# A change to a kernel

A Trainium2 kernel in raw Bass. Each change is traced through the code before it is run; then its result is given, and at the end why.

## The inputs

From the reference program:

~~~python
kernel_name = 'mk_gnn_ffn_d2_gnn_r8_4d6b20'
~~~

The reference program's inputs, by name, type and shape:

~~~text
x: float32 [1250, 512]
src: int32 [21250]
dst: int32 [21250]
L0_gnn_W: float32 [512, 512]
L0_gnn_b: float32 [512]
L0_gnn_gamma: float32 [512]
L0_gnn_beta: float32 [512]
L0_ffn_Wq: float32 [512, 1024]
L0_ffn_bq: float32 [1024]
L0_ffn_keys: float32 [8, 2, 256, 64]
L0_ffn_w_down: float32 [65536, 512]
L0_ffn_w_up: float32 [65536, 512]
L1_gnn_W: float32 [512, 512]
L1_gnn_b: float32 [512]
L1_ffn_W: float32 [8, 512, 512]
~~~

## The kernel

This version passes the check below. Parts that the changes do not touch are left out, as marked.

~~~python
from contextlib import ExitStack
import numpy as np
import concourse.bass as bass
from concourse import mybir
F32 = mybir.dt.float32
F16 = mybir.dt.float16
I32 = mybir.dt.int32
I16 = mybir.dt.int16
U32 = mybir.dt.uint32
ALU = mybir.AluOpType
ACT = mybir.ActivationFunctionType
AX = mybir.AxisListType
P = 128
N = 1250
D = 512
E = 21250
NT = -(-N // P)
# ... lines 18 to 20 left out
H = 8
NK = 256
HK = H * 8
# ... lines 24 to 34 left out
CODES = NT * WIN
# ... lines 36 to 43 left out
HALVES = {9 + i: (i // 2, i % 2) for i in range(2 * EARLY)}
PART_AFTER = {w: p for w, (p, half) in HALVES.items() if half}
# ... lines 46 to 53 left out
GS = 2
SHARES = 2
NG = HK // GS
RING = 10
SPARE = P - LAST
HELD = -(-LAST // SPARE)
WIDTH = -(-HK // (HELD + 1))
OWN = HELD * WIDTH
GUESTS = HK - OWN
NG_LAST = OWN // GS
GROUPS = (NT - 1) * NG + NG_LAST
# ... lines 65 to 69 left out
LATE_AT = XR - PER_ROUND
MOST = (NPAD + BINS * (P - 1)) // P
FIRST_ROUND = 1
ROUNDS = FIRST_ROUND + -(-(MOST - EARLY_TILES) // PER_ROUND)
FEWEST = FIRST_ROUND + -(-(NT - EARLY_TILES) // PER_ROUND)
SLOTS = EARLY_TILES + (ROUNDS - FIRST_ROUND) * PER_ROUND
PLACES = BINS * NT + PER_ROUND
BATCHES = [(0, 4), (4, 7), (7, NT)]
SCALES_AFTER = {4: 0, 7: 1}
PLACED_AFTER = {5: 0}
CLEARS = -(-PLACES * ROW // NPAD)
WIDE = [(0, 512), (512, 512), (1024, NPAD - 1024)]
NU = NT
class Places:
# ... lines 84 to 90 stand in the diff
        self.finds = [s + s_lag + m_lag + 1 for s in scores]
        self.sums, self.best, self.place, self.codes = sums, sums + 1, sums + 2, sums + 3
        self.match, self.rows, self.index, self.exps, self.softmax = sums + 4, sums + 5, sums + 6, sums + 5, sums + 11
# ... lines 94 to 100 stand in the diff
GATHER, GATHERED, WEIGHT, WEIGHTED = 18, 20, 25, 27
SECOND = Places(-28, -23, -21, -18, 2, [-16, -12, -8, -4], 4, [2 * h - 8 for h in range(H)], 3, 2, 14)
def at_search(i, g):
    return [(i + a, FINAL if i + a == NT - 1 else (None, FIRST, SECOND, STEADY)[min(i + a, 3)], g - NG * (a - 1)) for a in (1, 2, 3) if i + a < NT and (a < 3 or i + a > 2)]
def groups_of(i):
    return NG if i < NT - 1 else NG_LAST
class AfterTile:
    def __init__(self, i):
        self.add, self.flip, self.stats, self.root, self.copy, self.inv = (9, 10, 10, 11, 12, 14) if i < NT - 1 else (8, 9, 9, 10, 11, 12)
        self.times = [14, 15, 16, 17] if i < NT - 1 else [12, 12, 13, 13]
        self.keep = 20 if i < NT - 1 else 14
UNIT_TILES = [(0, 1), (2, 3), (4, 5), (6, 7), (8, 9)]
PAIRED = 4
TWO_BANKS = (PAIRED - 1) * NU + 4
UNIT_MM, UNIT_ADD, WIDEN = {}, {}, {}
for p_ in range(PAIRED):
    step_, add_ = (5, 6) if p_ < PAIRED - 1 else (3, 4)
    for u_ in range(NU):
        m_ = (2 * p_ + 2) * NG + 22 + step_ * u_
# ... lines 120 to 122 left out
SCALED = {(2 * PAIRED) * NG + 28 + 3 * u_: u_ for u_ in range(NU)}
BEGUN = {(NT - 1) * NG + 23 + u_: u_ for u_ in range(3)}
for q_ in range(3):
    WIDEN[(NT - 1) * NG + (15, 19, 21)[q_]] = 3 * PAIRED + q_
# ... lines 127 to 138 left out
def lay_out(nc, ctx, k):
    def sb(name, cols, dt=F32, rows=P):
        return ctx.enter_context(nc.sbuf_tensor(name, [rows, cols], dt))
# ... lines 142 to 238 left out
    k.deg = sb("deg", 3 * NT)
    k.dsq = sb("dsq", 3 * NT)
# ... lines 241 to 256 left out
    k.best = sb("best", HK)
# ... lines 258 to 265 left out
    k.sm = sb("sm", HK)
    k.ex = k.sm
    k.ssum = sb("ssum", 2 * H)
    k.prob = sb("prob", 2 * HK)
    k.inner = sb("inner", HK)
# ... lines 271 to 298 left out
    def ps(name, cols, dt=F32):
        return ctx.enter_context(nc.psum_tensor(name, [P, cols], dt))
# ... lines 301 to 310 left out
    k.slot = [k.big[:, s * 1024:(s + 1) * 1024] for s in range(16)]
    k.slot += [k.AT[:, NT * NPAD // 2 + s * 1024:NT * NPAD // 2 + (s + 1) * 1024] for s in range(RING * GS - 16)]
    k.few = k.AT[:, 0:NT * NPAD // 2].bitcast(I16)
    k.few0 = k.wide[:, 0:NPAD // 2].bitcast(I16)
    k.Y = [banks[2], banks[5]]
    k.O = [k.tr[0][:, :], k.tr[1][:, :]]
    k.Yh = [banks[3], banks[4], banks[5], banks[1]]
# ... lines 318 to 324 left out
def program(nc, x_d, xt_d, src_d, dst_d, w0t_d, par_d, wq_d, keys_d, wdu_d, w1_d, b1_d, we_d, out_d):
    k = Net()
    with ExitStack() as ctx:
        k.nc = nc
        lay_out(nc, ctx, k)
        def sem(name):
            return ctx.enter_context(nc.semaphore(name))
# ... lines 332 to 379 left out
        k.dego_ready = sem("dego_ready")
        k.degosq_ready = sem("degosq_ready")
# ... lines 382 to 401 left out
        k.y_kept = sem("y_kept")
        k.sc_ready = sem("sc_ready")
# ... lines 404 to 406 left out
        k.y_hosted = sem("y_hosted")
# ... lines 408 to 429 left out
        k.exp_in = sem("exp_in")
        k.exp_done = sem("exp_done")
        k.prob_ready = sem("prob_ready")
        k.inner_ready = sem("inner_ready")
# ... lines 434 to 459 left out
        k.landed = [ctx.enter_context(nc.semaphore(f"landed{r}")) for r in range(RING)]
# ... lines 461 to 479 left out
def sync_program(sp, k):
    sp.wait_ge(k.edges_pre, 1)
    full, even = (NS - 1) * SPAN, EVEN * SPAN
    for c, d in enumerate((k.dst_d, k.src_d)):
        cols = slice(c * SPAN, (c + 1) * SPAN)
        sp.dma_start(k.ei[0:EVEN, cols], d[0:even].rearrange("(q n) -> q n", n=SPAN)).then_inc(k.edges_in, 16)
    for c, d in enumerate((k.dst_d, k.src_d)):
        cols = slice(c * SPAN, (c + 1) * SPAN)
# ... lines 488 to 515 left out
    sp.wait_ge(k.grp_done, GROUPS + RING)
# ... lines 517 to 531 left out
    landed = sp.snap(rounds * 16)
# ... lines 533 to 537 left out
    for r in range(XR):
        sp.wait_ge(k.stored[r], 16 if r < LATE_AT else landed)
        sp.sem_inc(k.finished, 1)
def pool_program(pool, k):
# ... lines 542 to 584 left out
    for t in range(NT):
# ... lines 586 to 589 left out
        pool.tensor_tensor(loops(t), loops(t), k.ident[:, :], ALU.subtract)
# ... lines 591 to 596 left out
    for i in range(NT):
        if i == 0:
            pool.wait_ge(k.cleared, 16 * CLEARS)
        for g in range(groups_of(i)):
            if g == 0:
                pool.wait_ge(k.idx_ready, i + SHARES if i else 1)
            if i == 0 and g and g % (NG // SHARES) == 0:
                pool.wait_ge(k.idx_ready, g // (NG // SHARES) + 1)
            n = i * NG + g
            r = n % RING
            pool.wait_ge(k.grp_done, n + 1)
            for s in range(GS):
                j = g * GS + s
                pool.indirect_dma_start(
                    out=k.slot[r * GS + s], out_offset=None, in_=k.wdu_d,
                    in_offset=bass.IndirectOffsetOnAxis(ap=k.idx[i % 2][:, j:j + 1], axis=0),
                ).then_inc(k.landed[r], 16)
# ... lines 614 to 642 left out
    pool.tensor_scalar(k.zxv[:, :, D + 2:ROW], k.ids.unsqueeze(2), -1.0, ID0, ALU.mult, ALU.add)
# ... lines 644 to 649 left out
    def store(m, r):
        pool.wait_ge(k.x4_done, m + 1)
        pool.sem_inc(k.x4_seen, 1)
# ... lines 653 to 673 left out
def column(eng, k, value, most):
    return k.nc.s_assert_within(eng.snap(value), 0, most,
                                skip_runtime_bounds_check_because="low <= row < NS, the looped row at most FIXED after it")
def XW_BANK(k, t):
    return k.banks[(3, 4, 5, 2)[t % 4]]
def act_program(act, k):
# ... lines 680 to 682 left out
    act.activation(k.iotaX, k.iotai[:, 0:P].unsqueeze(2).to_broadcast([P, P, BLOCK]), copy).then_inc(k.iota_ready, 1)
# ... lines 684 to 693 left out
    act.activation(k.wmean, k.banks[2], copy, scale=1.0 / D).then_inc(k.wmean_ready, 1)
# ... lines 695 to 701 left out
    def keep_xw(t):
# ... lines 703 to 705 left out
        else:
            act.activation(xw(t), XW_BANK(k, t), copy, scale=k.comb[:, t:t + 1]).then_inc(k.xw_ready, 1)
    def scale_early():
        act.wait_ge(k.coef_ready, 1)
        act.drain()
        for t in range(LATE):
            act.activation(xw(t), xw(t), copy, scale=k.comb[:, t:t + 1]).then_inc(k.xw_ready, 1)
    def roots():
        act.wait_ge(k.degs_ready, 1)
        act.activation(k.dsq[:, 0:2 * NT], k.deg[:, 0:2 * NT], ACT.Sqrt).then_inc(k.degsq_ready, 1)
        act.wait_ge(k.stats0, 1)
        act.activation(k.rs[:, 0:NT], k.mv[:, NT:2 * NT], ACT.Sqrt, bias=k.eps[:, :]).then_inc(k.sd0_ready, 1)
# ... lines 718 to 724 left out
    def row_sums(t):
# ... lines 726 to 730 left out
        act.activation(k.unused[t % 2 * 2], tile, copy, accum_out=k.rsum[:, t:t + 1]).then_inc(k.summed, 1)
        act.activation(k.unused[t % 2 * 2 + 1], tile, ACT.Square, bias=tile[:, 0:1], scale=-1.0,
                       accum_out=k.rsum[:, NT + t:NT + t + 1]).then_inc(k.summed, 1)
# ... lines 734 to 753 left out
    def row_roots(o):
        act.wait_ge(k.bnvar_ready, o + 2)
        act.activation(k.bsd[:, o:o + 2], k.bmv[:, FT + o:FT + o + 2], ACT.Sqrt, bias=k.eps[:, :]).then_inc(k.bnsd_ready, 1)
        table_of(ACT.Gelu, o + 1)
        act.wait_ge(k.bn_ready, o // 2 + 1)
    def gelu(o, i0, i1):
        piece = k.outT[:, o * NPAD + i0 * P:o * NPAD + i1 * P]
        act.activation(piece, piece, ACT.Gelu, bias=k.bsc[:, FT + o:FT + o + 1],
                       scale=k.bsc[:, o:o + 1]).then_inc(k.gelu_done, 1)
    table_of(ACT.Sqrt, 0)
# ... lines 764 to 766 left out
    table_of(ACT.Sqrt, 2)
# ... lines 768 to 771 left out
    table_of(ACT.Sqrt, 4)
    def y_root(i):
        act.wait_ge(k.yvar_ready, i + 1)
        act.activation(k.tsd[:, 0:1], k.tmv[:, 2:3], ACT.Sqrt, bias=k.eps[:, :]).then_inc(k.ysd_ready, 1)
    def x_root(i):
        act.wait_ge(k.xvar_ready, i + 1)
        act.activation(k.tsd[:, 1:2], k.tmv[:, 3:4], ACT.Sqrt, bias=k.eps[:, :]).then_inc(k.xsd_ready, 1)
    def copy_yT(i):
        act.wait_ge(k.yt_ready, i + 1)
        act.activation(k.yT[:, :], k.YT, copy).then_inc(k.yT_done, 1)
    def y_norm(i):
        act.wait_ge(k.yco_ready, i + 1)
        act.activation(k.y[:, :], k.x[:, i * D:(i + 1) * D], ACT.Identity, bias=k.yco[:, i % 2 * 2 + 1:i % 2 * 2 + 2],
                       scale=k.yco[:, i % 2 * 2:i % 2 * 2 + 1]).then_inc(k.y_ready, 1)
    def keep_y(i):
        if i >= 2:
            act.wait_ge(k.inner_ready, (i - 1) * NG)
# ... lines 789 to 792 left out
        act.activation(k.Y[i % 2], k.x[:, i * D:(i + 1) * D], ACT.Identity, bias=k.yco[:, i % 2 * 2 + 1:i % 2 * 2 + 2],
                       scale=k.yco[:, i % 2 * 2:i % 2 * 2 + 1]).then_inc(k.y_kept, 1)
    def tables():
# ... lines 796 to 799 left out
        act.activation(k.takes[:, LAST:P], k.ident[:, LAST:P], copy, scale=0.0)
        act.activation(k.hosts[:, :, 0:LAST], own.unsqueeze(1).to_broadcast([P, HELD, LAST]), copy, scale=0.0)
        act.activation(k.hosts[:, :, LAST:P], guests, copy)
        act.activation(k.both[:, :, 0:LAST], own.unsqueeze(1).to_broadcast([P, HELD, LAST]), copy)
# ... lines 804 to 807 left out
    def copy_q(i, c):
        act.wait_ge(k.q_ready, 4 * i + c + 1)
        if 2 * c + i * H >= 4:
            act.wait_ge(k.s_ready, i * H + 2 * c - 2)
        for h in (2 * c, 2 * c + 1):
            act.activation(k.qT[:, (h % 4) * P:(h % 4 + 1) * P], k.Q[:, (h % 4) * P:(h % 4 + 1) * P], ACT.Identity,
                           bias=k.par[:, 4 * FT + h:4 * FT + h + 1]).then_inc(k.qT_done, 1)
    def copy_scores(i, h):
# ... lines 816 to 818 left out
        act.activation(k.sc[h % 2].rearrange("p (c n) -> p c n", c=2), k.S[:, :, 0:NK], copy).then_inc(k.sc_ready, 1)
# ... lines 820 to 824 left out
            act.wait_ge(k.g_ready, units_through(q - 2) if q < LAST_WIDE - 1 else PAIRED * NU)
        for s, j in enumerate(UNIT_TILES[q // 3]):
            ins = act.activation(widened(k, q, s, n), k.few[:, j * NPAD + c0:j * NPAD + c0 + n], copy)
        ins.then_inc(k.wide_ready, 1)
    def scale_sums(t):
        act.wait_ge(k.g_used, (PAIRED - 1) * NU + t + 1)
        piece = k.agg1[:, t * D:(t + 1) * D]
        act.activation(piece, piece, copy, scale=k.dri[:, NT + t:NT + t + 1]).then_inc(k.sums_scaled, 1)
    def copy_xf(i):
        act.wait_ge(k.x2_flipped, i + 1)
        if i >= 3:
            act.wait_ge(k.g_ready, ((i - 3) // 2 + 1) * NU)
        act.activation(k.g[i % 3], k.TK[i % 2], copy).then_inc(k.xf_ready, 1)
    def keep_g(i):
# ... lines 839 to 846 stand in the diff
            y_root(i)
        if g == at.y_norm:
            y_norm(i)
        if g == at.y_copy:
            copy_yT(i)
        if g == at.y_keep and i < NT - 1:
            keep_y(i)
        if g in at.q_copy:
            copy_q(i, at.q_copy.index(g))
        if g in at.s_copy:
            copy_scores(i, at.s_copy.index(g))
        if g == at.exps:
# ... lines 859 to 864 stand in the diff
                copy_xf(i - 1)
            if i and g == AfterTile(i).keep:
                keep_g(i - 1)
            for j, at, place in at_search(i, g):
                search_step(j, at, place)
            n = i * NG + g
            if n in WIDEN:
                widen(WIDEN[n])
            if n in SCALED:
                scale_sums(SCALED[n])
            if i == NT - 2 and g == TABLES:
                tables()
            if i == NT - 2 and g == ROUTED:
                keep_routes()
            if i == NT - 1 and g == 0:
                act.wait_ge(k.routes_ready, 1)
            act.wait_ge(k.inner_ready, n + 1)
            act.wait_ge(k.grp_done, n + 1 - DB + RING)
            for s in range(GS):
                j = g * GS + s
                c = (n % DB) * GS + s
                to = k.ident[:, :] if i < NT - 1 else k.routes[:, j // WIDTH * P:(j // WIDTH + 1) * P]
                ins = act.activation(k.diag[:, c * P:(c + 1) * P], to, ACT.Relu,
                                     scale=k.inner[:, j:j + 1])
            ins.then_inc(k.diag_ready, 1)
    def first_scores(h):
        act.wait_ge(k.s_ready, h + 1)
        if h >= 4:
            act.wait_ge(k.topk_done, h - 3)
        act.activation(k.sc[h // 2 % 2].rearrange("p (c n) -> p c n", c=2), k.S[:, :, 0:NK], copy).then_inc(k.sc_ready, 1)
# ... lines 895 to 912 stand in the diff
    x_root(NT - 1)
    keep_g(NT - 1)
    def row_squares(t):
        less_mean = k.mv[:, t:t + 1]
        act.wait_ge(k.x3_done, t + 1)
        act.activation(less_mean, k.rsum[:, t:t + 1], copy, scale=-1.0 / D)
        act.drain()
        if t >= 2:
            act.wait_ge(k.var4_ready, t - 1)
        act.activation(k.squares[t % 2], k.zx[t][:, 0:D], ACT.Square, bias=less_mean,
                       accum_out=k.mv[:, NT + t:NT + t + 1]).then_inc(k.var4_ready, 1)
    for a, b in BATCHES:
        for t in range(a, b):
            row_squares(t)
        act.wait_ge(k.var4_ready, b)
        act.activation(k.rs[:, a:b], k.mv[:, NT + a:NT + b], ACT.Sqrt, bias=k.eps[:, :],
                       scale=1.0 / D).then_inc(k.sd4_ready, 1)
    def norm_z(m, part, r, landed):
        act.wait_ge(k.zn_ready, m)
        act.wait_ge(k.loaded[r], landed)
        act.activation(k.zn[part], k.xb[r][:, 0:D], ACT.Identity, bias=k.xb[r][:, D + 1:D + 2],
                       scale=k.xb[r][:, D:D + 1]).then_inc(k.zn_ready, 1)
# ... lines 935 to 947 left out
def dve_program(dve, k):
# ... lines 949 to 961 left out
    dve.tensor_reduce(k.mm[:, 0:1], ed, AX.X, ALU.min)
    dve.tensor_reduce(k.mm[:, 1:2], ed, AX.X, ALU.max)
    dve.drain()
    dve.tensor_tensor(ed, ed, md, ALU.subtract)
    dve.tensor_tensor(es, es, ms, ALU.subtract)
# ... lines 967 to 980 left out
    dve.tensor_reduce(k.mask, k.ident[:, :].rearrange("p (s c) -> p c s", c=4), AX.X, ALU.add)
    def one_hots(out, codes, n, block):
        cols = slice(block * BLOCK, (block + 1) * BLOCK)
        return dve.tensor_tensor(out[:, 0:n, cols], codes[:, cols].unsqueeze(1).to_broadcast([P, n, BLOCK]),
                                 k.iotaX[:, 0:n, :], ALU.is_equal)
    def histogram_hots():
        dve.wait_ge(k.edgeT_done, 4)
        for block in range(4):
            cols = slice(block * BLOCK, (block + 1) * BLOCK)
            dve.tensor_tensor(k.lo_hot[block].rearrange("p g s c -> p s g c"),
                              k.lo16[:, cols].rearrange("p (g c) -> p g c", c=4).unsqueeze(1).to_broadcast([P, WIN, BLOCK // 4, 4]),
                              k.iotaX[:, 0:WIN, :].rearrange("p s (g c) -> p s g c", c=4), ALU.is_equal)
            dve.tensor_tensor(k.hi_hot[block], k.hi16[:, cols].unsqueeze(1).to_broadcast([P, NW, BLOCK]),
                              k.iotaX[:, 0:NW, :], ALU.is_equal)
            dve.drain().then_inc(k.hist_ready, 1)
    def centered(f):
        dve.wait_ge(k.wmean_ready, 1)
        rows = k.w0[:, f * D:(f + 1) * D]
        dve.tensor_tensor(rows, rows, k.wmean, ALU.subtract).then_inc(k.wc_dve, 1)
    dve.wait_ge(k.lowT_ready, 1)
    lo, hi, ln, pos = (k.lh[:, c:c + 1] for c in range(4))
    dve.tensor_reduce(lo, k.acc[0][0:NW, 0:NS], AX.X, ALU.min)
    dve.tensor_reduce(hi, k.acc[0][0:NW, NS:2 * NS], AX.X, ALU.max)
# ... lines 1004 to 1008 left out
    dve.tensor_tensor(ln, hi, lo, ALU.subtract)
# ... lines 1010 to 1034 left out
    def row_moments():
# ... lines 1036 to 1039 left out
        dve.tensor_tensor(k.roff[:, 0:NT].unsqueeze(2), k.mv[:, 0:NT].unsqueeze(2), firsts, ALU.subtract)
# ... lines 1041 to 1043 left out
        dve.scalar_tensor_tensor(k.mv[:, NT:2 * NT], k.rsum[:, NT:2 * NT], 1.0 / D, k.roff[:, NT:2 * NT], ALU.mult, ALU.subtract)
        dve.drain().then_inc(k.stats0, 1)
    def marks(w, first, words, later):
# ... lines 1047 to 1050 left out
        for row in range(FIXED):
            for c in range(2):
                ins = dve.tensor_scalar(k.fixed[w % 3][2 * row + c], k.iota,
                                        k.key[:, 2 * row + c:KEYS][:, bass.ds(base, 1)], -float(CODES * w),
                                        ALU.subtract, ALU.is_equal)
# ... lines 1056 to 1058 left out
        with dve.Fori(first, end) as row:
            col = column(dve, k, (row + shift) * 2, 2 * (NS - 1))
            half = dve.snap((row & 1) * (2 * CODES))
            dve.wait_ge(k.looped_used, row + 1)
            for c in range(2):
                ins = dve.tensor_scalar(k.looped[:, c * CODES:][:, bass.ds(half, CODES)], k.iota,
                                        k.key[:, 2 * FIXED + c:KEYS][:, bass.ds(col, 1)],
                                        -float(CODES * w), ALU.subtract, ALU.is_equal)
# ... lines 1067 to 1080 left out
    def residual(t):
        tile = k.x[:, t * D:(t + 1) * D]
        dve.tensor_scalar(tile, tile, k.pq[:, t:t + 1], k.pq[:, NT + t:NT + t + 1], ALU.mult, ALU.subtract)
    def out_degrees(n, t0, t1):
        c0, cols, _ = DEGREES[n]
        dve.tensor_reduce(k.degout[:, n * NT + t0:n * NT + t1],
                          k.AT[:, t0 * NPAD:t1 * NPAD].rearrange("p (j c) -> p j c", c=NPAD)[:, :, c0:c0 + cols], AX.X, ALU.add)
# ... lines 1088 to 1093 left out
    dve.tensor_tensor(prod, k.tr[0][:, 0:4 * NW].rearrange("p (h c) -> p h c", c=4),
                      k.mask.unsqueeze(1).to_broadcast([P, NW, 4]), ALU.mult)
    dve.drain()
    dve.tensor_reduce(k.hs, prod, AX.X, ALU.add)
# ... lines 1098 to 1100 left out
    dve.tensor_scalar(k.deg[:, 0:NT], k.tr[1][:, 0:NT], 1.0, None, ALU.add)
    dve.tensor_scalar(k.deg[:, NT:2 * NT], k.tr[1][:, 0:NT], 1.0, None, ALU.max)
# ... lines 1103 to 1106 left out
    dve.reciprocal(k.dri[:, 0:2 * NT], k.dsq[:, 0:2 * NT])
    dve.wait_ge(k.sd0_ready, 1)
    dve.reciprocal(k.rs[:, NT:2 * NT], k.rs[:, 0:NT])
# ... lines 1110 to 1134 left out
    def row_scales(o):
        rows, shifts = slice(o, o + 2), slice(FT + o, FT + o + 2)
# ... lines 1137 to 1140 left out
        dve.tensor_tensor(k.bnm[:, rows], bias, k.bnm[:, rows], ALU.subtract)
        dve.wait_ge(k.bnsd_ready, o // 2 + 1)
        dve.reciprocal(k.bsd[:, rows], k.bsd[:, rows])
# ... lines 1144 to 1159 left out
    dve.tensor_scalar(k.deg[:, 2 * NT:3 * NT], k.degout[:, 0:NT], -1.0, 1.0, ALU.add, ALU.max)
    dve.drain().then_inc(k.dego_ready, 1)
# ... lines 1162 to 1172 left out
    def y_stats(i):
        dve.bn_stats(k.tst[:, 0:6], k.x[:, i * D:(i + 1) * D])
        dve.drain()
        dve.bn_aggr(k.tmv[:, 0:4:2], k.tst[:, 0:6]).then_inc(k.yvar_ready, 1)
    def y_inv(i):
        dve.wait_ge(k.ysd_ready, i + 1)
        inv = k.yco[:, i % 2 * 2:i % 2 * 2 + 1]
        dve.reciprocal(inv, k.tsd[:, 0:1])
        dve.drain()
        dve.scalar_tensor_tensor(k.yco[:, i % 2 * 2 + 1:i % 2 * 2 + 2], k.tmv[:, 0:1], -1.0, inv, ALU.mult,
                                 ALU.mult).then_inc(k.yco_ready, 1)
    def x_add(i):
        dve.wait_ge(k.grp_done, i * NG + groups_of(i) + RING)
# ... lines 1186 to 1192 left out
    def x_inv(i):
        dve.wait_ge(k.xsd_ready, i + 1)
        dve.reciprocal(k.tsd[:, 3:4], k.tsd[:, 1:2])
        dve.drain()
        dve.tensor_tensor(k.hco[:, 0:1], k.tsd[:, 3:4], k.dri[:, i + 2 * NT:i + 2 * NT + 1], ALU.mult).then_inc(k.hco_ready, 1)
    def center_w1():
        dve.wait_ge(k.share_psum, 1)
        for f in range(FT):
            dve.tensor_tensor(k.w1[f], k.w1[f], k.G[0], ALU.subtract).then_inc(k.w1_centred, 1)
# ... lines 1202 to 1209 left out
    def maxes(i, h):
        dve.wait_ge(k.sc_ready, i * H + h + 1)
# ... lines 1212 to 1219 left out
    def sums():
        dve.drain()
        shape = [P, H, 8, 8]
        t1 = k.top[:, 0:HK].rearrange("p (h a) -> p h a", h=H).unsqueeze(3).to_broadcast(shape)
        t2 = k.top[:, HK:2 * HK].rearrange("p (h b) -> p h b", h=H).unsqueeze(2).to_broadcast(shape)
        dve.tensor_tensor(k.all.rearrange("p (h a b) -> p h a b", h=H, a=8), t1, t2, ALU.add)
        dve.tensor_copy(k.topf[:, :], k.topi[:, :])
    def best():
        dve.drain()
        for h in range(H):
            dve.max(k.best[:, h * 8:h * 8 + 8], k.all[:, h * 64:(h + 1) * 64])
    def place():
        dve.drain()
        for h in range(H):
            dve.max_index(k.pos[:, h * 8:h * 8 + 8], k.best[:, h * 8:h * 8 + 8], k.all[:, h * 64:(h + 1) * 64])
    def codes():
        dve.drain()
        best = k.best[:, :].rearrange("p (h a) -> p h a", a=8)
        dve.tensor_tensor(k.sm[:, :].rearrange("p (h a) -> p h a", a=8), best,
                          best[:, :, 0:1].to_broadcast([P, H, 8]), ALU.subtract).then_inc(k.exp_in, 1)
# ... lines 1240 to 1243 left out
    def match():
        dve.drain()
        dve.tensor_tensor(k.pickh.rearrange("p (j a) -> p j a", a=8),
                          k.posf[:, :].unsqueeze(2).to_broadcast([P, 2 * HK, 8]),
                          k.iota8h[:, :].unsqueeze(1).to_broadcast([P, 2 * HK, 8]), ALU.is_equal)
    def rows():
        dve.drain()
        pick4 = k.pickh.rearrange("p (h j a) -> p h j a", h=2 * H, a=8)
        dve.tensor_tensor(pick4, pick4, k.topf[:, :].rearrange("p (h a) -> p h a", a=8).unsqueeze(2)
                          .to_broadcast([P, 2 * H, 8, 8]), ALU.mult)
    def index(i):
        dve.drain()
        dve.tensor_reduce(k.iab[:, :], k.pickh.rearrange("p (j a) -> p j a", a=8), AX.X, ALU.add)
        dve.drain()
        if i < NT - 1:
            dve.scalar_tensor_tensor(k.idx[i % 2][:, :], k.iab[:, 0:HK], float(NK), k.iab[:, HK:2 * HK],
                                     ALU.mult, ALU.add).then_inc(k.idx_ready, 1)
        else:
# ... lines 1262 to 1268 stand in the diff
        dve.reciprocal(k.ssum[:, H:2 * H], k.ssum[:, 0:H])
        dve.drain()
        dve.tensor_tensor(k.prob[:, (i % 2) * HK:(i % 2 + 1) * HK].rearrange("p (h a) -> p h a", a=8), ex,
                          k.ssum[:, H:2 * H].unsqueeze(2).to_broadcast([P, H, 8]), ALU.mult)
        dve.drain()
        if i == NT - 1:
            dve.sem_inc(k.weights_known, 1)
    def keep_rows():
        dve.wait_ge(k.rows_psum, 1)
        dve.tensor_copy(k.idx[(NT - 1) % 2][:, 0:OWN], k.gather_psum).then_inc(k.idx_ready, 1)
    def keep_weights():
        dve.wait_ge(k.weights_psum, 1)
        dve.tensor_copy(k.prob[:, (NT - 1) % 2 * HK:(NT - 1) % 2 * HK + OWN], k.weight_psum).then_inc(k.weights_kept, 1)
        dve.drain()
    def search_step(i, at, g):
        if g == at.y_stats:
            y_stats(i)
        if g == at.y_inv:
            y_inv(i)
        if g in at.maxes:
            maxes(i, at.maxes.index(g))
        if g in at.finds:
            finds(i, at.finds.index(g))
        if g == at.sums:
            sums()
        if g == at.best:
            best()
        if g == at.place:
            place()
        if g == at.codes:
            codes()
        if g == at.match:
            match()
        if g == at.rows:
            rows()
        if g == at.index:
# ... lines 1305 to 1312 stand in the diff
            if i and g == AfterTile(i).stats:
                x_stats(i - 1)
            if i and g == AfterTile(i).inv:
                x_inv(i - 1)
            if n in UNIT_ADD:
                add_unit(UNIT_ADD[n])
            if n - LATER_ADD in LATER:
                add_gelu(LATER[n - LATER_ADD])
            if n == W1_CENTRED:
# ... lines 1322 to 1346 stand in the diff
        for c in range(2):
            dve.max(k.top[:, c * HK + h * 8:c * HK + h * 8 + 8], both[:, c * NK:(c + 1) * NK])
        dve.drain()
        for c in range(2):
            ins = dve.max_index(k.topi[:, c * HK + h * 8:c * HK + h * 8 + 8],
                                k.top[:, c * HK + h * 8:c * HK + h * 8 + 8], both[:, c * NK:(c + 1) * NK])
        ins.then_inc(k.topk_done, 1)
        h = h + 1
        dve.wait_ge(k.s_ready, h + 1)
        for c in range(2):
            dve.max(k.top[:, c * HK + h * 8:c * HK + h * 8 + 8], k.S1[c])
        dve.drain()
        for c in range(2):
            ins = dve.max_index(k.topi[:, c * HK + h * 8:c * HK + h * 8 + 8],
                                k.top[:, c * HK + h * 8:c * HK + h * 8 + 8], k.S1[c])
        ins.then_inc(k.topk_done, 1)
    def first_part(b):
        hh = H // SHARES
        at, n = b * hh * 8, hh * 8
        heads = slice(at, at + n)
        dve.drain()
        shape = [P, hh, 8, 8]
        every = k.all[:, b * hh * 64:(b + 1) * hh * 64]
        t1 = k.top[:, at:at + n].rearrange("p (h a) -> p h a", h=hh).unsqueeze(3).to_broadcast(shape)
        t2 = k.top[:, HK + at:HK + at + n].rearrange("p (h b) -> p h b", h=hh).unsqueeze(2).to_broadcast(shape)
        dve.tensor_tensor(every.rearrange("p (h a b) -> p h a b", h=hh, a=8), t1, t2, ALU.add)
        rows_of = k.topf[:, 2 * at:2 * (at + n)]
        dve.tensor_copy(rows_of.rearrange("p (c j) -> p c j", c=2),
                        k.topi[:, :].rearrange("p (c j) -> p c j", c=2)[:, :, heads])
        dve.drain()
        for h in range(b * hh, (b + 1) * hh):
            dve.max(k.best[:, h * 8:h * 8 + 8], k.all[:, h * 64:(h + 1) * 64])
        dve.drain()
        for h in range(b * hh, (b + 1) * hh):
            dve.max_index(k.pos[:, h * 8:h * 8 + 8], k.best[:, h * 8:h * 8 + 8], k.all[:, h * 64:(h + 1) * 64])
        dve.drain()
        places = slice(2 * at, 2 * (at + n))
        dve.tensor_scalar(k.posab[:, 2 * at:2 * at + n], k.pos[:, heads], 3, None, ALU.logical_shift_right)
        dve.tensor_scalar(k.posab[:, 2 * at + n:2 * (at + n)], k.pos[:, heads], 7, None, ALU.bitwise_and)
        dve.drain()
        dve.tensor_copy(k.posf[:, places], k.posab[:, places])
        dve.drain()
        marked = k.pickh[:, 8 * 2 * at:8 * 2 * (at + n)]
        dve.tensor_tensor(marked.rearrange("p (j a) -> p j a", a=8),
                          k.posf[:, places].unsqueeze(2).to_broadcast([P, 2 * n, 8]),
                          k.iota8h[:, :].unsqueeze(1).to_broadcast([P, 2 * n, 8]), ALU.is_equal)
        dve.drain()
        marked4 = marked.rearrange("p (h j a) -> p h j a", h=2 * hh, a=8)
        dve.tensor_tensor(marked4, marked4, rows_of.rearrange("p (h a) -> p h a", a=8).unsqueeze(2)
                          .to_broadcast([P, 2 * hh, 8, 8]), ALU.mult)
        dve.drain()
        dve.tensor_reduce(k.iab[:, places], marked.rearrange("p (j a) -> p j a", a=8), AX.X, ALU.add)
        dve.drain()
        dve.scalar_tensor_tensor(k.idx[0][:, heads], k.iab[:, 2 * at:2 * at + n], float(NK),
                                 k.iab[:, 2 * at + n:2 * (at + n)], ALU.mult, ALU.add).then_inc(k.idx_ready, 1)
    y_stats(0)
# ... lines 1403 to 1422 stand in the diff
    dve.tensor_tensor(lt8, k.iota8[:, :].unsqueeze(1).to_broadcast([P, BINS, BINS]),
                      k.iota8[:, :].unsqueeze(2).to_broadcast([P, BINS, BINS]), ALU.is_lt)
    x_add(NT - 1)
    x_stats(NT - 1)
    x_inv(NT - 1)
    dve.drain()
    def row_scales(n):
        a, b = BATCHES[n]
        dve.wait_ge(k.sd4_ready, n + 1)
        inv = k.zxv[:, a:b, D:D + 1]
        less_mean = k.mv[:, a:b].unsqueeze(2)
        dve.reciprocal(inv, k.rs[:, a:b].unsqueeze(2))
        dve.tensor_tensor(k.z0[:, a:b].unsqueeze(2), k.zxv[:, a:b, 0:1], less_mean, ALU.add)
        dve.drain()
        dve.tensor_tensor(k.z0[:, a:b].unsqueeze(2), k.z0[:, a:b].unsqueeze(2), inv, ALU.mult)
        dve.tensor_tensor(k.zxv[:, a:b, D + 1:D + 2], less_mean, inv, ALU.mult)
        dve.drain()
    def binned(a, b, firsts):
        gtb = k.gtb.rearrange("p (t b) -> p t b", t=NT)[:, a:b, :]
        dve.tensor_tensor(gtb, k.bins[:, :].unsqueeze(1).to_broadcast([P, b - a, BINS - 1]),
                          firsts.to_broadcast([P, b - a, BINS - 1]), ALU.is_lt)
        dve.drain()
        dve.tensor_reduce(k.mem[:, a:b], gtb, AX.X, ALU.add)
        dve.drain()
        dve.tensor_tensor(k.sel.rearrange("p (t b) -> p t b", t=NT)[:, a:b, :],
                          k.iota8[:, :].unsqueeze(1).to_broadcast([P, b - a, BINS]),
                          k.mem[:, a:b].unsqueeze(2).to_broadcast([P, b - a, BINS]), ALU.is_equal).then_inc(k.sel_ready, 1)
    def placed(n):
# ... lines 1451 to 1455 left out
        dve.tensor_reduce(k.posn[:, a:b], rank.rearrange("p (t b) -> p t b", b=BINS), AX.X, ALU.add)
# ... lines 1457 to 1461 left out
    def scaled(n):
        a, b = BATCHES[n]
        row_scales(n)
        binned(a, b, k.z0[:, a:b].unsqueeze(2))
    for t in range(NT):
# ... lines 1467 to 1470 left out
        dve.scalar_tensor_tensor(k.zx[t][:, 0:D], k.F[t % 6], k.dri[:, NT + t:NT + t + 1],
                                 k.x[:, t * D:(t + 1) * D], ALU.mult, ALU.add,
                                 accum_out=k.rsum[:, t:t + 1]).then_inc(k.x3_done, 1)
# ... lines 1474 to 1483 left out
    dve.tensor_tensor(cmp_, k.RK[1][:, 0:BINS].unsqueeze(2).to_broadcast([P, BINS, NT]),
                      k.thr[:, :].unsqueeze(1).to_broadcast([P, BINS, NT]), ALU.is_gt)
    dve.drain()
    dve.tensor_reduce(k.tiles, cmp_, AX.X, ALU.add)
    dve.drain()
    dve.tensor_tensor(lt8, lt8, k.tiles.unsqueeze(1).to_broadcast([P, BINS, BINS]), ALU.mult)
    dve.drain()
    dve.tensor_reduce(k.base, lt8, AX.X, ALU.add)
    dve.drain()
    cmps = k.cmps.rearrange("p (m b) -> p m b", m=SLOTS)
    dve.tensor_tensor(cmps, k.base.unsqueeze(1).to_broadcast([P, SLOTS, BINS]),
                      k.iotas.unsqueeze(2).to_broadcast([P, SLOTS, BINS]), ALU.is_le)
    dve.drain()
    dve.tensor_reduce(k.binf, cmps, AX.X, ALU.add)
    dve.drain()
    dve.tensor_tensor(cmps, cmps, k.base.unsqueeze(1).to_broadcast([P, SLOTS, BINS]), ALU.mult)
# ... lines 1500 to 1502 left out
    dve.tensor_reduce(k.begins, cmps, AX.X, ALU.max)
    dve.drain()
    dve.scalar_tensor_tensor(k.ati, k.at, -float(NT), k.begins, ALU.add, ALU.subtract)
# ... lines 1506 to 1512 left out
    dve.tensor_reduce(k.fullf, k.begun, AX.X, ALU.add)
# ... lines 1514 to 1516 left out
    def finish(m, part, r, stored):
        if stored is not None:
# ... lines 1519 to 1533 left out
def pe_program(pe, k):
# ... lines 1535 to 1555 left out
        ins = pe.transpose(k.acc[0][0:NW, c * NS:(c + 1) * NS], k.ov[:, (2 + c) * NW:(3 + c) * NW],
                           k.ident[0:NS, 0:NS])
# ... lines 1558 to 1593 left out
    def window(w, first, words, later):
# ... lines 1595 to 1607 left out
        with pe.Fori(first, end) as row:
            col = column(pe, k, (row + shift) * 2, 2 * (NS - 1))
            half = pe.snap((row & 1) * (2 * CODES))
            pe.wait_ge(k.looped_ready, row + 1)
            for c in range(2):
                ins = chunk(w, col, 2 * FIXED + c, k.looped[:, c * CODES:][:, bass.ds(half, CODES)], False, False)
# ... lines 1614 to 1640 left out
    pe.sem_inc(k.looped_used, 2)
# ... lines 1642 to 1655 left out
    for w in range(6, NW):
# ... lines 1657 to 1663 left out
        if w in HALVES:
            p, half = HALVES[w]
            part(p, range(half * NT // 2, (half + 1) * NT // 2))
    for w in range(NW, 9 + 2 * EARLY):
        p, half = HALVES[w]
        part(p, range(half * NT // 2, (half + 1) * NT // 2))
# ... lines 1670 to 1688 left out
    def flip_y(i):
        pe.wait_ge(k.y_ready, i + 1)
        for f in range(FT):
            ins = pe.transpose(k.YT[:, f * P:(f + 1) * P], k.y[:, f * P:(f + 1) * P], ident)
        ins.then_inc(k.yt_ready, 1)
    def queries(i, c):
        pe.wait_ge(k.yT_done, i + 1)
        if c:
            pe.wait_ge(k.qT_done, i * H + 2 * c)
        for h in (2 * c, 2 * c + 1):
            for f in range(FT):
                ins = pe.matmul(k.Q[:, (h % 4) * P:(h % 4 + 1) * P],
                                k.wq[:, f * H * P + h * P:f * H * P + (h + 1) * P],
                                k.yT[:, f * P:(f + 1) * P], start=(f == 0), stop=(f == FT - 1))
        ins.then_inc(k.q_ready, 1)
    def scores(i, h):
        pe.wait_ge(k.qT_done, i * H + h + 1)
        if i * H + h:
            pe.wait_ge(k.sc_ready, i * H + h)
        for c in range(2):
            half = slice(64 * c, 64 * c + 64)
            ins = pe.matmul(k.S[:, c, 0:NK], k.qT[half, (h % 4) * P:(h % 4 + 1) * P],
                            k.keys[half, h * NK:(h + 1) * NK], start=True, stop=True)
# ... lines 1712 to 1728 left out
        ins = pe.matmul(k.TK[i % 2], k.g[i % 3][:, f * P:(f + 1) * P], k.w1[f], start=(f == 0), stop=(f == FT - 1))
# ... lines 1730 to 1736 left out
    def unit(n):
# ... lines 1738 to 1742 left out
        if n == TWO_BANKS:
            pe.wait_ge(k.inner_ready, (NT - 1) * NG)
# ... lines 1745 to 1759 left out
    def host_y(places):
        pe.wait_ge(k.inner_ready, (NT - 2) * NG)
        pe.wait_ge(k.sc_ready, NT * H)
        for h in places:
            ins = pe.matmul(k.Yh[h], k.both[:, h, :], k.y[:, :], start=True, stop=True)
        ins.then_inc(k.y_hosted, 1)
    def host_rows():
# ... lines 1767 to 1770 left out
        for h in range(HELD):
            ins = pe.matmul(k.gather_psum[:, h * WIDTH:(h + 1) * WIDTH], k.hosts[:, h, :], rows[:, HK - WIDTH:HK],
                            start=False, stop=(h == HELD - 1))
        ins.then_inc(k.rows_psum, 1)
    def host_weights():
        weights = k.prob[:, (NT - 1) % 2 * HK:((NT - 1) % 2 + 1) * HK]
        pe.wait_ge(k.weights_known, 1)
        pe.matmul(k.weight_psum, k.takes, weights[:, 0:OWN], start=True, stop=False)
        for h in range(HELD):
            ins = pe.matmul(k.weight_psum[:, (h + 1) * WIDTH - GUESTS:(h + 1) * WIDTH], k.hosts[:, h, :], weights[:, OWN:HK],
# ... lines 1781 to 1794 left out
    def search_step(i, at, g):
        if g == at.y_flip:
            flip_y(i)
        if g in at.queries:
            queries(i, at.queries.index(g))
        if g in at.scores:
            scores(i, at.scores.index(g))
    def tile(i):
        for g in range(groups_of(i)):
            for j, at, place in at_search(i, g):
                search_step(j, at, place)
            n = i * NG + g
# ... lines 1807 to 1830 left out
            for s in range(GS):
                row = k.slot[(n % RING) * GS + s][:, D:2 * D]
                c = ((n % DB) * GS + s) * P
                ins = pe.matmul(k.O[i % 2], k.diag[:, c:c + P], row,
                                start=(g == 0 and s == 0), stop=(g == groups_of(i) - 1 and s == GS - 1))
            ins.then_inc(k.grp_done, 1)
    pe.sem_inc(k.grp_done, RING)
    def first_scores(h):
        pe.wait_ge(k.qT_done, h + 1)
        if h == 1:
            pe.wait_ge(k.x1_done, 4)
        elif h % 2:
            pe.wait_ge(k.topk_done, h - 1)
        elif h:
            pe.wait_ge(k.sc_ready, h // 2)
        for c in range(2):
            half = slice(64 * c, 64 * c + 64)
            ins = pe.matmul(k.S1[c] if h % 2 else k.S[:, c, 0:NK], k.qT[half, (h % 4) * P:(h % 4 + 1) * P],
                            k.keys[half, h * NK:(h + 1) * NK], start=True, stop=True)
        ins.then_inc(k.s_ready, 1)
    unread(k.YT, k.wq[:, 0:D], 3)
    flip_y(0)
    for c in range(4):
# ... lines 1854 to 1861 stand in the diff
    for f in range(FT):
        times_w1(NT - 1, f)
    def earlier(n, tiles, begin):
        b = BATCHES[n][1]
        for t in tiles:
            c = max(BATCHES[n][0], t + 1)
            ins = pe.matmul(k.RK[0][:, c * BINS:b * BINS].rearrange("p (t b) -> p t b", b=BINS), k.ones1,
                            k.sel[:, t * BINS:(t + 1) * BINS].unsqueeze(1).to_broadcast([P, b - c, BINS]),
                            start=begin and t == 0, stop=(t == b - 2))
        return ins
    def ranks(n):
        a, b = BATCHES[n]
        if n:
# ... lines 1875 to 1908 left out
    def expert(m, part, freed, then):
# ... lines 1910 to 1912 left out
        if freed is not None:
# ... lines 1914 to 1916 left out
        if then is not None:
# ... lines 1918 to 1955 left out
~~~

## The check

Each version is built for the chip and then run in the instruction-level simulator with its race detector on. The run must end, and the outputs must be finite and agree with the reference within bounds. A version can fail by a data race, a semaphore race, a deadlock, NaN or inf, wrong values, a read of memory that it has not written, or a refusal by the build. The simulator fills memory that was never written with NaN and refuses most reads of bytes that still belong to an earlier tile.

## Change 1, to the kernel above

~~~diff
--- before.py
+++ after.py
@@ -84,7 +84,7 @@
     def __init__(self, y_stats, y_inv, y_norm, y_copy, y_keep, queries, q_lag, scores, s_lag, m_lag, sums):
         self.y_stats, self.y_root, self.y_inv, self.y_norm, self.y_flip = y_stats, y_stats, y_inv, y_norm, y_norm
         self.y_copy, self.y_keep = y_copy, y_keep
-        self.queries, self.q_copy = queries, [q + q_lag for q in queries]
+        self.queries, self.q_copy = queries, [None if q is None else q + q_lag for q in queries]
         self.scores = scores
         self.s_copy = [s + s_lag for s in scores]
         self.maxes = [s + s_lag + m_lag for s in scores]
@@ -94,7 +94,8 @@
 STEADY = Places(-36, -32, -32, -28, 2, [8 * c - 28 for c in range(4)], 4, [4 * h - 24 for h in range(H)], 4, 3, 13)
 LATER = {2 + 3 * i: 4 + i for i in range(NT - 4)}
 W1_MEANS, W1_CENTRED, LATER_ADD = NG + 3, NG + 6, 3
-FIRST = Places(-6, -4, -3, -1, 1, [0, 2, 6, 8], 1, [2 * h + 2 for h in range(H)], 1, 1, 19)
+FIRST = Places(None, None, None, None, 1, [None, None, 6, 8], 1, [2 * h + 2 for h in range(H)], 1, 1, 19)
+FIRST_GROUPS = (2, 4)
 FINAL = Places(-36, -32, -32, -28, 2, [8 * c - 28 for c in range(4)], 4, [4 * h - 24 for h in range(H)], 4, 3, 13)
 FINAL.codes, FINAL.match, FINAL.rows, FINAL.index = 15, 16, 16, 17
 TABLES, ROUTES, ROUTED, HOSTS, LAST_HOST = 1, 4, 7, 12, 28
@@ -839,8 +840,12 @@
         act.wait_ge(k.g_psum, i + 1)
         act.wait_ge(k.hco_ready, i + 1)
         act.activation(k.g[i % 3], k.TK[i % 2], copy, scale=k.hco[:, 0:1]).then_inc(k.g_kept, 1)
+    def first_exps(b):
+        half = slice(b * HK // SHARES, (b + 1) * HK // SHARES)
+        act.wait_ge(k.exp_in, b + 1)
+        act.activation(k.ex[:, half], k.sm[:, half], ACT.Exp).then_inc(k.exp_done, 1)
     def exps(i):
-        act.wait_ge(k.exp_in, i + 1)
+        act.wait_ge(k.exp_in, i + SHARES)
         act.activation(k.ex[:, :], k.sm[:, :], ACT.Exp).then_inc(k.exp_done, 1)
     def search_step(i, at, g):
         if g == at.y_root:
@@ -859,6 +864,8 @@
             exps(i)
     def tile(i):
         for g in range(groups_of(i)):
+            if i * NG + g == FIRST_GROUPS[1]:
+                first_exps(1)
             if i and g == AfterTile(i).root:
                 x_root(i - 1)
             if i and g == AfterTile(i).copy:
@@ -895,18 +902,21 @@
     y_root(0)
     y_norm(0)
     copy_yT(0)
+    y_root(1)
+    act.wait_ge(k.dego_ready, 1)
+    act.activation(k.dsq[:, 2 * NT:3 * NT], k.deg[:, 2 * NT:3 * NT], ACT.Sqrt).then_inc(k.degosq_ready, 1)
+    y_norm(1)
     for c in range(4):
         copy_q(0, c)
         if c == 3:
+            copy_yT(1)
             gelu(2, 4, NT)
             gelu(3, 4, NT)
         first_scores(2 * c)
+    for c in range(2):
+        copy_q(1, c)
     keep_y(0)
-    exps(0)
-    act.wait_ge(k.dego_ready, 1)
-    act.activation(k.dsq[:, 2 * NT:3 * NT], k.deg[:, 2 * NT:3 * NT], ACT.Sqrt).then_inc(k.degosq_ready, 1)
-    for g in range(FIRST.y_root, 0):
-        search_step(1, FIRST, g)
+    first_exps(0)
     for i in range(NT):
         tile(i)
     copy_xf(NT - 1)
@@ -1262,7 +1272,7 @@
             dve.scalar_tensor_tensor(k.iab[:, 0:HK], k.iab[:, 0:HK], float(NK), k.iab[:, HK:2 * HK],
                                      ALU.mult, ALU.add).then_inc(k.rows_known, 1)
     def softmax(i):
-        dve.wait_ge(k.exp_done, i + 1)
+        dve.wait_ge(k.exp_done, i + SHARES)
         ex = k.ex[:, :].rearrange("p (h a) -> p h a", a=8)
         dve.tensor_reduce(k.ssum[:, 0:H], ex, AX.X, ALU.add)
         dve.drain()
@@ -1305,8 +1315,25 @@
             index(i)
         if g == at.softmax:
             softmax(i)
+    def products(i, g):
+        n = i * NG + g
+        r = n % RING
+        if g == 0:
+            if i < NT - 1:
+                dve.wait_ge(k.y_kept, i + 1)
+            else:
+                dve.wait_ge(k.y_hosted, 2)
+        dve.wait_ge(k.landed[r], (n // RING + 1) * (16 * GS))
+        for s in range(GS):
+            j = g * GS + s
+            row = k.slot[r * GS + s][:, 0:D]
+            ins = dve.tensor_tensor_reduce(
+                out=row, in0=row, in1=k.Y[i % 2] if i < NT - 1 else k.Yh[j // WIDTH],
+                scale=k.prob[:, (i % 2) * HK + j:(i % 2) * HK + j + 1], scalar=0.0, op0=ALU.mult, op1=ALU.add,
+                accum_out=k.inner[:, j:j + 1])
+        ins.then_inc(k.inner_ready, 1)
     def tile(i):
-        for g in range(groups_of(i)):
+        for g in range(0 if i else FIRST_GROUPS[1], groups_of(i)):
             n = i * NG + g
             if i and g == AfterTile(i).add:
                 x_add(i - 1)
@@ -1322,25 +1349,11 @@
                 center_w1()
             for j, at, place_ in at_search(i, g):
                 search_step(j, at, place_)
-            r = n % RING
             if i == NT - 2 and g == GATHERED:
                 keep_rows()
             if i == NT - 2 and g == WEIGHTED:
                 keep_weights()
-            if g == 0:
-                if i < NT - 1:
-                    dve.wait_ge(k.y_kept, i + 1)
-                else:
-                    dve.wait_ge(k.y_hosted, 2)
-            dve.wait_ge(k.landed[r], (n // RING + 1) * (16 * GS))
-            for s in range(GS):
-                j = g * GS + s
-                row = k.slot[r * GS + s][:, 0:D]
-                ins = dve.tensor_tensor_reduce(
-                    out=row, in0=row, in1=k.Y[i % 2] if i < NT - 1 else k.Yh[j // WIDTH],
-                    scale=k.prob[:, (i % 2) * HK + j:(i % 2) * HK + j + 1], scalar=0.0, op0=ALU.mult, op1=ALU.add,
-                    accum_out=k.inner[:, j:j + 1])
-            ins.then_inc(k.inner_ready, 1)
+            products(i, g)
     def first_pair(h):
         dve.wait_ge(k.sc_ready, h // 2 + 1)
         both = k.sc[h // 2 % 2]
@@ -1403,20 +1416,43 @@
     y_inv(0)
     for i in range(1, 4):
         add_gelu(i)
-    for b in range(SHARES):
-        first_pair(4 * b)
-        first_pair(4 * b + 2)
-        first_part(b)
-    sums_of = k.best[:, :].rearrange("p (h a) -> p h a", a=8)
-    dve.tensor_tensor(k.sm[:, :].rearrange("p (h a) -> p h a", a=8), sums_of,
-                      sums_of[:, :, 0:1].to_broadcast([P, H, 8]), ALU.subtract).then_inc(k.exp_in, 1)
-    dve.sem_inc(k.sc_ready, H // 2)
-    softmax(0)
+    dve.drain()
+    y_stats(1)
+    y_inv(1)
     dve.wait_ge(k.degosq_ready, 1)
     dve.reciprocal(k.dri[:, 2 * NT:3 * NT], k.dsq[:, 2 * NT:3 * NT])
-    dve.drain()
-    for g in range(FIRST.y_stats, 0):
-        search_step(1, FIRST, g)
+    def first_softmax(b):
+        hh = H // SHARES
+        half = slice(b * hh * 8, (b + 1) * hh * 8)
+        ex = k.ex[:, half].rearrange("p (h a) -> p h a", a=8)
+        dve.wait_ge(k.exp_done, b + 1)
+        dve.tensor_reduce(k.ssum[:, b * hh:(b + 1) * hh], ex, AX.X, ALU.add)
+        dve.drain()
+        dve.reciprocal(k.ssum[:, H + b * hh:H + (b + 1) * hh], k.ssum[:, b * hh:(b + 1) * hh])
+        dve.drain()
+        dve.tensor_tensor(k.prob[:, half].rearrange("p (h a) -> p h a", a=8), ex,
+                          k.ssum[:, H + b * hh:H + (b + 1) * hh].unsqueeze(2).to_broadcast([P, hh, 8]), ALU.mult)
+        dve.drain()
+    def less_best(b):
+        half = slice(b * HK // SHARES, (b + 1) * HK // SHARES)
+        sums_of = k.best[:, half].rearrange("p (h a) -> p h a", a=8)
+        dve.tensor_tensor(k.sm[:, half].rearrange("p (h a) -> p h a", a=8), sums_of,
+                          sums_of[:, :, 0:1].to_broadcast([P, H // SHARES, 8]), ALU.subtract).then_inc(k.exp_in, 1)
+    first_pair(0)
+    first_pair(2)
+    first_part(0)
+    less_best(0)
+    first_pair(4)
+    first_softmax(0)
+    for g in range(FIRST_GROUPS[0]):
+        products(0, g)
+    first_pair(6)
+    dve.sem_inc(k.sc_ready, H // 2)
+    for g in range(*FIRST_GROUPS):
+        products(0, g)
+    first_part(1)
+    less_best(1)
+    first_softmax(1)
     for i in range(NT):
         tile(i)
     lt8 = k.lt8.rearrange("p (a b) -> p a b", a=BINS)
@@ -1854,8 +1890,9 @@
         queries(0, c)
         first_scores(2 * c)
         first_scores(2 * c + 1)
-    for g in range(FIRST.y_flip, 0):
-        search_step(1, FIRST, g)
+    flip_y(1)
+    for c in range(2):
+        queries(1, c)
     for i in range(NT):
         tile(i)
     flip_x2(NT - 1)
~~~

### Trace

**Step 1. The hunks.**
- `Places`: `q_copy` lets `None` through.
- `FIRST`: the y steps and queries 0 and 1 of tile 1 become `None`; queries stay at 6 and 8, `y_keep` at 1, scores at 2h+2. `FIRST_GROUPS = (2, 4)`.
- ACT: `first_exps(b)` on halves of `sm`/`ex`; `exps(i)` waits `i + SHARES`; `first_exps(1)` opens group 4 of tile 0.
- ACT prologue: `y_root(1)`, the `dsq` root and `y_norm(1)` move ahead of the queries; `copy_yT(1)` follows `copy_q(0, 3)`; `copy_q(1, 0..1)`, `keep_y(0)` and `first_exps(0)` close it.
- DVE: `softmax` waits `i + SHARES`; `products` is factored out; `tile(0)` starts at group 4.
- DVE prologue: `y_stats(1)`/`y_inv(1)` move early; the softmax comes in halves; products 0..3 are interleaved with the pairs.
- PE: `flip_y(1)` and `queries(1, 0..1)` replace the negative-step loop.

**Step 2. Does any step vanish?** NG = 64/2 = 32. The DVE tile loop now skips g = 0..3. For tile 1, `maxes` start at 2+1+1 = 4 and finds at 5. For tile 2, the place is g-32, and `y_stats` = -28 falls at g = 4, still inside the loop. `STEADY` at g-64 begins later. `LATER` gives DVE work at n = 2+3 = 5, and the units begin at n = 86 or later. Nothing falls in 0..3 except products, and those are issued by hand. `None == g` and `g in [None, None, 6, 8]` are harmless, and `index(6)` is 2, as `queries(1, 2)` needs.

**Step 3. Semaphore counts.** `exp_in` gets 1 from `less_best(0)`, 2 from `less_best(1)`, and 3 from `codes` of tile 1, against waits of 1, 2 and `1 + SHARES` = 3. The last tile waits 9+2 = 11, and 2+9 increments exist. `exp_done` is identical in form: 1, 2, 3. `inner_ready` still gets one per group in order. `sc_ready` goes 1..4 from ACT, then +4 from DVE after `first_pair(6)` has waited for 4. ACT's ninth needs `s_ready` 9, which needs PE past `sc_ready` 8. The two incrementers are therefore ordered.

**Step 4. Is there a cycle in the prologue?** ACT `y_root(1)` needs `yvar_ready` 2, which DVE gives after `add_gelu(1..3)`. `y_inv(1)` needs ACT's `ysd_ready` 2. `dego_ready` was raised earlier on DVE, and DVE's `degosq_ready` wait stands after `y_inv(1)`, so these advance.

ACT `copy_yT(1)` waits for `yt_ready` 2 before `first_scores(6)`. PE reaches `flip_y(1)` after its `first_scores(6)` (`sc_ready` 3, from ACT head 4) and `first_scores(7)` (`qT_done` 8 and `topk_done` 6). DVE `first_pair(4)` supplies 6, needing `sc_ready` 3 and `s_ready` 6. None needs ACT's `first_scores(6)`, so the wait closes.

`copy_q(1, 1)` needs `s_ready` 8+2-2 = 8, given by PE head 7. `first_softmax(0)` on DVE needs `first_exps(0)`, behind `keep_y(0)`; DVE has already finished `first_pair(4)`, so PE and ACT are free to get there.

**Step 5. A cycle through groups 0..3?** `products(0, 0)` needs `y_kept` 1 and landed rows. Pool needs `idx_ready` 1 from `first_part(0)`; share two is needed only at g = 16. PE at g = 2 issues `scores(1, 0)` with `sc_ready` 8; DVE raises it after products 0 and 1, which need no later PE group. ACT at g = 3 does `copy_scores(1, 0)`; its guard is left out. All eight `topk_done` increments precede products 2 and 3 on DVE, so a guard on `topk_done` up to 8 would be met. ACT then meets `first_exps(1)`, fed by `less_best(1)`, which follows products 3. `first_softmax(1)` then resumes DVE. No cycle shows.

**Step 6. SBUF reuse.**
- `k.y`: `y_norm(1)` follows `copy_yT(0)`, which waited for `flip_y(0)`. `keep_y(0)` reads `k.x` and `yco[0:2]`, not `k.y`; `y_inv(1)` writes `yco[2:4]`.
- `k.yT`: `copy_yT(1)` follows `copy_q(0, 3)`, which waits `q_ready` 4, hence after all queries of tile 0.
- `qT`: `copy_q(1, 0)` waits `s_ready` 6, past heads 4 and 5; `copy_q(1, 1)` waits 8.
- `tmv`/`tsd`: `y_stats(1)` follows `y_inv(0)` on DVE with `dve.drain()` between, and `y_root(1)` waits for it.
- `sm`, `ex`, `ssum`, `prob`: halves 0:32 and 32:64. Products 0..3 read `prob` columns 0..7, written by `first_softmax(0)`, which ends in a drain. `k.best` is drained in `first_part` before `less_best` reads it.

**Step 7. PSUM Q and YT.** `queries(1, 0)` waits `yT_done` 2, after `copy_q(0, 3)` on ACT, so slots 0..3 are read out. `queries(1, 1)` waits `qT_done` 10. `flip_y(1)` follows `first_scores(7)`, which waited `qT_done` 8, so even a bank shared by YT and Q would be safe.

**Step 8. S1 against the new overlap.** This is the hard place: `first_pair(6)` reads `k.S1` on DVE after products 0 and 1, while ACT may do `keep_y(1)` into `banks[5]` at g = 1 and PE starts `k.O[0]` in `tr[0]` at g = 0. Formerly the whole search of tile 0 preceded both. The Trainium skill's PSUM page makes any two engines in one bank and quadrant a collision, so an overlap would be a race. Where S1 lies is left out, as are four lines of `keep_y`. The old code already let `keep_y(0)` write `banks[2]` with no printed wait on the S1 reads, which hints that S1 lies away from that bank. From g = 2, PE's `scores` hold behind `sc_ready` 8, raised after `first_pair(6)` has issued. The printed lines show no clash, but do not exclude one.

**Step 9. The early `sem_inc`.** `dve.sem_inc(k.sc_ready, H // 2)` now follows `max_index` without a drain, so by the PSUM page it does not prove completion. What it releases on the printed lines is PE writing `k.S`, whose last reader was ACT's `first_scores(6)`, counted in `sc_ready` 4. DVE reads `k.sc` and `k.S1` there, not `k.S`, so the early firing harms nothing.

**Step 10. Weighing.** Counts, waits and SBUF reuse agree, and no cycle is visible. The riskiest new access is the S1 read in `first_pair(6)` beside `keep_y(1)` and the first `k.O` matmuls; only the left-out lines settle it. For the moved `yT` write, `act.wait_ge(k.q_ready, 4 * i + c + 1)` closes the hazard. A pass is forecast, with a PSUM data race as the main alternative.

Verdict before the run: it passes the check (chance of passing: 60 in 100).

### Result

The version passed the check. It also gave the right result on a Trainium2 chip.

## Why change 1 passed

A near version deadlocked:

~~~text
DeadlockException: Deadlock detected!
simulate(): machine quiescent with 33 timeline(s) still parked — deadlock:
  core 0 I-109: parked on SemWait { wait: SyncWait { sync_type: semaphore, id: 195, ant_name: Some("q_ready"), wait_mode: sem_ge_imm, wait_value: Some(40), wait_reg: None }, receive_overhead_ns: 0 }
  core 0 I-16225: parked on SemWait { wait: SyncWait { sync_type: semaphore, id: 204, ant_name: Some("diag_ready"), wait_mode: sem_ge_imm, wait_value: Some(5), wait_reg: None }, receive_overhead_ns: 29 }
[cut]
~~~

From that version to this one:

~~~diff
--- before.py
+++ after.py
@@ -96,5 +96,5 @@
 W1_MEANS, W1_CENTRED, LATER_ADD = NG + 3, NG + 6, 3
 FIRST = Places(None, None, None, None, 1, [None, None, 6, 8], 1, [2 * h + 2 for h in range(H)], 1, 1, 19)
-FIRST_GROUPS, HALF_GROUPS = (2, 4), NG // SHARES
+FIRST_GROUPS = (2, 4)
 FINAL = Places(-36, -32, -32, -28, 2, [8 * c - 28 for c in range(4)], 4, [4 * h - 24 for h in range(H)], 4, 3, 13)
 FINAL.codes, FINAL.match, FINAL.rows, FINAL.index = 15, 16, 16, 17
@@ -865,4 +865,6 @@
     def tile(i):
         for g in range(groups_of(i)):
+            if i * NG + g == FIRST_GROUPS[1]:
+                first_exps(1)
             if i and g == AfterTile(i).root:
                 x_root(i - 1)
@@ -884,6 +886,4 @@
             if i == NT - 1 and g == 0:
                 act.wait_ge(k.routes_ready, 1)
-            if n == FIRST_GROUPS[1]:
-                first_exps(1)
             act.wait_ge(k.inner_ready, n + 1)
             act.wait_ge(k.grp_done, n + 1 - DB + RING)
~~~

The tightest place is tile 0, group 4 on ACT. There `at_search` gives `(2, SECOND, -28)`, since 4 - 32 = -28, and `SECOND.y_root` is -28. So ACT runs `y_root(2)`, which waits for `yvar_ready` 3. DVE raises that in `y_stats(2)`, in its own group 4, after the prologue's `first_softmax(1)`, which waits for `exp_done` 2. Only `first_exps(1)` gives that second increment.

Here `if i * NG + g == FIRST_GROUPS[1]:` stands at the top of the ACT loop body, ahead of the search steps, so `first_exps(1)` issues before `y_root(2)`. Its `exp_in` 2 comes from `less_best(1)`, which needs nothing later from ACT.

The near version had `if n == FIRST_GROUPS[1]:` after the search steps. ACT then waited in `y_root(2)` for DVE, and DVE in `first_softmax(1)` for ACT. The message fits: `diag_ready` 5 is the value ACT would reach by finishing group 4, and the waiter is likely PE, whose line is left out. The `q_ready` 40 wait equals 4·9+4, and its owner is not printed. The two waits of the cycle are not in the uncut part. The rule comes from the code: an in-order queue must not place a wait on DVE ahead of an increment that DVE itself waits for before it can satisfy that wait.

The trace in hindsight. The forecast was right. One detail in step 6 is wrong: `ssum` has 16 columns, so its halves are 0:4 and 4:8, with the reciprocals in 8:12 and 12:16, and not 0:32 and 32:64. The halves are disjoint all the same. The deciding step is 5, and it is incomplete: it says "ACT then meets `first_exps(1)`" without looking at what else ACT runs at group 4. Step 2 had found that `y_stats` = -28 falls at g = 4, but the matching `y_root(2)` on ACT was never set against `first_exps(1)`, so the one order that matters was not closed.

Step 8 rested on left-out lines for where S1 lies and part of `keep_y`; step 5 did so for the guard in `copy_scores`. The pass settles both for the simulator, whose race detector was on, and the chip run gave the right result.

To carry over. When a producer call is moved into another engine's loop so that two queues interleave, list every wait that the same loop trip issues ahead of it, steps looked up for later tiles included, and check that none needs an instruction behind the consumer of that call.
